# A change to a kernel

A Trainium2 kernel in raw Bass. Each change is traced through the code before it is run; then its result is given, and at the end why.

## The reference

~~~python
import numpy as np
import jax
import jax.numpy as jnp
def _softmax(x, axis=-1):
    return jax.nn.softmax(x, axis=axis)
def _gelu(x):
    return jax.nn.gelu(x, approximate=True)
def _silu(x):
    return jax.nn.silu(x)
def _sigmoid(x):
    return jax.nn.sigmoid(x)
def _layernorm(x, axis=-1, eps=1e-05):
    m = jnp.mean(x, axis=axis, keepdims=True)
    v = jnp.var(x, axis=axis, keepdims=True)
    return (x - m) / jnp.sqrt(v + eps)
def _scatter_add(tgt, idx, src, axis=0):
    return tgt.at[idx].add(src)
def _segment_sum(src, seg, n):
    return jax.ops.segment_sum(src, seg, n)
kernel_name = 'mk_rec_standalone_d1_rec_r8_4c93f6'
def setup_inputs(seed: int=0):
    np.random.seed(seed)
    _w = jnp.asarray
    def _rec_inputs():
        import jax
        import jax.numpy as jnp
        _rk = jax.random.key(seed)
        r_x = jax.random.bernoulli(jax.random.fold_in(_rk, 1), 0.0009984, (1024, 10202)).astype(jnp.float32)
        return r_x
    r_x = _rec_inputs()
    def _L0_rec_setup():
        import jax, jax.numpy as jnp
        import numpy as np
        VOCAB = 10202
        DIM = 32
        BATCH = 512
        key = jax.random.key(seed)
        k1, k2 = jax.random.split(key)
        x = (jax.random.uniform(k1, (BATCH, VOCAB), dtype=jnp.float32) < 0.001).astype(jnp.float32)
        w = jax.random.normal(k2, (VOCAB, DIM), dtype=jnp.float32) * 0.05
        b = jnp.zeros((DIM,), dtype=jnp.float32)
        return {'x': x, 'w': w, 'b': b}
    _L0_rec_all = _L0_rec_setup()
    _L0_rec_in = {k: v for k, v in _L0_rec_all.items() if k in ('w', 'b')}
    del _L0_rec_all
    return {'r_x': r_x, 'L0_rec_w': _L0_rec_in['w'], 'L0_rec_b': _L0_rec_in['b']}
def reference(r_x, L0_rec_w, L0_rec_b):
    import jax
    import jax.numpy as jnp
    def _L0_rec_ref(x, w, b):
        import jax, jax.numpy as jnp
        import numpy as np
        VOCAB = 10202
        DIM = 32
        BATCH = 512
        h = jax.nn.sigmoid(x @ w + b)
        y_pred = jax.nn.sigmoid(h @ w.T)
        return y_pred
    y = _L0_rec_ref(r_x, L0_rec_w, L0_rec_b)
    return y
_drawn_inputs = setup_inputs
def setup_inputs(seed=0):
    import zlib
    import numpy as np
    out = dict(_drawn_inputs(seed))
    spreads = {'L0_rec_b': (0.0, 2.0)}
    factors = {'r_x': 8.0}
    for name, (base, spread) in spreads.items():
        noise = np.random.default_rng([zlib.crc32(name.encode()), seed]).standard_normal(out[name].shape)
        drawn = base * np.exp(spread * noise) if base else spread * noise
        out[name] = jnp.asarray(drawn.astype(out[name].dtype))
    for name, factor in factors.items():
        out[name] = (out[name] * factor).astype(out[name].dtype)
    return out
~~~

## The kernel

This version passes the check below.

~~~python
import concourse.bass as bass
from concourse import mybir
from contextlib import ExitStack
def rec_autoencoder(nc: bass.Bass, x: bass.AP, w: bass.AP, b: bass.AP, y: bass.AP):
    f32 = mybir.dt.float32
    f32r = mybir.dt.float32r
    ALU = mybir.AluOpType
    ACT = mybir.ActivationFunctionType
    ROWS, V = x.shape
    D = w.shape[1]
    P = 128
    GROUPS = P // D
    TILES = ROWS // P
    BLOCKS = -(-V // P)
    LAST = V - (BLOCKS - 1) * P
    ROUND = 4
    ROUNDS = BLOCKS // ROUND
    CHUNK_ROUNDS = 4
    CHUNK = CHUNK_ROUNDS * ROUND * P
    CHUNKS = ROUNDS // CHUNK_ROUNDS
    BANK = 512
    PAIR = 2 * BANK
    PAIRS = -(-V // PAIR)
    BEHIND = 3
    LAG = 2
    SPLIT_AT = 4
    H_COPIES = 2
    TURNED = 4
    FILLS = BLOCKS // ROUND
    FILL_FROM = 6
    assert V > (PAIRS - 1) * PAIR and BLOCKS % (ROUND * CHUNK_ROUNDS) == 0 and ROUNDS == 2 * PAIRS
    x_tiles = x.rearrange("(t p) v -> t p v", p=P)
    y_tiles = y.rearrange("(t p) v -> t p v", p=P)
    def chunk_cols(c):
        return slice(c * CHUNK, min(V, (c + 1) * CHUNK))
    def pair_cols(k):
        return slice(k * PAIR, min(V, (k + 1) * PAIR))
    ctx = ExitStack()
    with ctx:
        def sb(name, shape, dt=f32):
            return ctx.enter_context(nc.sbuf_tensor(name, shape, dt))
        def pb(name, shape):
            return ctx.enter_context(nc.psum_tensor(name, shape, f32))
        def sem(name):
            return ctx.enter_context(nc.semaphore(name))
        x_sb = sb("x_sb", [P, 2 * CHUNKS, CHUNK])
        y_sb = sb("y_sb", [P, CHUNKS, CHUNK])
        w_sb = sb("w_sb", [P, BLOCKS, D])
        w_stack = sb("w_stack", [P, BLOCKS * P], f32r)
        turned = sb("turned", [P, TURNED, ROUND * P])
        quarters = sb("quarters", [P, P])
        h_sb = sb("h_sb", [P, 2, P])
        h_stack = sb("h_stack", [P, 2, P], f32r)
        bias = sb("bias", [P, 1])
        warm = sb("warm", [1, 1])
        ident = sb("ident", [P, P])
        same_d = sb("same_d", [P, P])
        parts = y_sb[:, :, :].rearrange("p a b -> p (a b)").rearrange("p (c g d) -> p c g d", g=GROUPS, d=D)
        turn_ps = [pb(f"turn_ps{i}", [P, BANK]) for i in range(2)]
        sum_ps = [pb(f"sum_ps{i}", [P, BANK]) for i in range(2)]
        logit_ps = [pb(f"logit_ps{i}", [P, PAIR]) for i in range(2)]
        w_loaded = sem("w_loaded")
        w_padded = sem("w_padded")
        bias_loaded = sem("bias_loaded")
        consts_ready = sem("consts_ready")
        pool_step = sem("pool_step")
        part_rounded = sem("part_rounded")
        part_left = sem("part_left")
        parts_copied = sem("parts_copied")
        w_turned = sem("w_turned")
        w_stacked_dve = sem("w_stacked_dve")
        w_stacked_act = sem("w_stacked_act")
        x_loaded = [sem(f"x_loaded{i}") for i in range(2 * CHUNKS)]
        round_turned = sem("round_turned")
        round_copied = sem("round_copied")
        round_summed = sem("round_summed")
        quarters_copied = sem("quarters_copied")
        sum_ready = sem("sum_ready")
        h_ready = sem("h_ready")
        h_split = sem("h_split")
        logits_ready = sem("logits_ready")
        probs_ready = sem("probs_ready")
        stored = [sem(f"stored{i}") for i in range(CHUNKS)]
        def fill_bank(f):
            return logit_ps[f // 2 % 2][:, f % 2 * BANK:(f % 2 + 1) * BANK]
        def fill_stack(f):
            return w_stack[:, f * BANK:(f + 1) * BANK]
        def fills_after(t, r):
            at = ROUNDS * t + r - FILL_FROM - 1
            return [at, at + 1] if at % 2 == 0 and 0 <= at < FILLS else []
        block = ctx.enter_context(nc.Block())
        @block.sync
        def _(sp):
            def load(t, parity, c):
                cols = chunk_cols(c)
                slot = parity * CHUNKS + c
                sp.dma_start(x_sb[:, slot, 0:cols.stop - cols.start],
                             x_tiles[t, :, cols]).then_inc(x_loaded[slot], 16)
            def store(t, k):
                if k % 2:
                    cols = chunk_cols(k // 2)
                    sp.wait_ge(probs_ready, PAIRS * t + k + 1)
                    sp.dma_start(y_tiles[t, :, cols],
                                 y_sb[:, k // 2, 0:cols.stop - cols.start]).then_inc(stored[k // 2], 16)
            def tile_step(t, parity, loads, stores, late_stores):
                for r in range(ROUNDS):
                    if loads and r % CHUNK_ROUNDS == CHUNK_ROUNDS - 1:
                        sp.wait_ge(round_turned, ROUNDS * t + r + 1)
                        load(t + 2, parity, r // CHUNK_ROUNDS)
                    if r % 2:
                        k = r // 2
                        if k < BEHIND and late_stores:
                            store(t - 2, PAIRS - BEHIND + k)
                        if k >= BEHIND and stores:
                            store(t - 1, k - BEHIND)
            for t in range(2):
                for c in range(CHUNKS):
                    load(t, t, c)
            tile_step(0, 0, True, False, False)
            tile_step(1, 1, True, True, False)
            with sp.Fori(0, (TILES - 4) // 2) as i:
                for e in range(2):
                    tile_step(2 * i + 2 + e, e, True, True, True)
            for t in range(TILES - 2, TILES):
                tile_step(t, t % 2, False, True, True)
            for k in range(BEHIND):
                store(TILES - 2, PAIRS - BEHIND + k)
            for k in range(PAIRS):
                store(TILES - 1, k)
            for c in range(CHUNKS):
                sp.wait_ge(stored[c], 16 * TILES)
        @block.gpsimd
        def _(pool):
            steps = [0]
            def step(ins):
                steps[0] += 1
                ins.then_inc(pool_step, 1)
                pool.wait_ge(pool_step, steps[0])
            nc.gpsimd.memset(w_sb[:, BLOCKS - 1, :], 0.0).then_inc(w_padded, 1)
            step(nc.gpsimd.memset(ident[:, :], 0.0))
            step(nc.gpsimd.affine_select(out=ident[:, :], in_=ident[:, :], compare_op=ALU.not_equal, fill=1.0,
                                         base=0, pattern=[[-1, P]], channel_multiplier=1))
            step(nc.gpsimd.memset(same_d[:, :], 0.0))
            for g in range(GROUPS):
                v = same_d[:, :].rearrange("p (g d) -> p g d", d=D)
                ins = nc.gpsimd.affine_select(out=v, in_=v, compare_op=ALU.not_equal, fill=1.0,
                                              base=-g * D, pattern=[[0, GROUPS], [-1, D]], channel_multiplier=1)
                if g < GROUPS - 1:
                    step(ins)
            ins.then_inc(consts_ready, 1)
        @block.scalar
        def _(act):
            def decode(t, k, first):
                cols = pair_cols(k)
                n = cols.stop - cols.start
                act.wait_ge(logits_ready, PAIRS * t + k + 1)
                if not first and k % 2 == 0:
                    act.wait_ge(stored[k // 2], 16 * t)
                at = k % 2 * PAIR
                nc.scalar.activation(y_sb[:, k // 2, at:at + n], logit_ps[k % 2][:, 0:n],
                                     ACT.Sigmoid).then_inc(probs_ready, 1)
            def encode(t, parity):
                act.wait_ge(sum_ready, t + 1)
                for out in (h_sb, h_stack):
                    nc.scalar.activation(out[:, parity, :], sum_ps[parity][:, 0:P], ACT.Sigmoid,
                                         bias=bias[:, 0:1]).then_inc(h_ready, 1)
            def fill(f):
                act.wait_ge(w_turned, f + 1)
                nc.scalar.copy(fill_stack(f), fill_bank(f)).then_inc(w_stacked_act, 1)
            def tile_step(t, parity):
                for k in range(PAIRS):
                    if k == 1:
                        encode(t - 1, parity)
                    if k < BEHIND:
                        decode(t - 2, PAIRS - BEHIND + k, False)
                    else:
                        decode(t - 1, k - BEHIND, False)
            act.dma_start(w_sb[:, 0:BLOCKS - 1, :],
                          w[0:(BLOCKS - 1) * P, :].rearrange("(c p) d -> p c d", p=P)).then_inc(w_loaded, 16)
            act.wait_ge(w_padded, 1)
            act.dma_start(w_sb[0:LAST, BLOCKS - 1, :], w[(BLOCKS - 1) * P:V, :]).then_inc(w_loaded, 16)
            for g in range(GROUPS):
                act.dma_start(bias[g * D:(g + 1) * D, 0:1], b.rearrange("(d o) -> d o", o=1)).then_inc(bias_loaded, 16)
            act.wait_ge(consts_ready, 1)
            nc.scalar.activation(warm[0:1, 0:1], ident[0:1, 0:1], ACT.Sigmoid)
            act.wait_ge(part_rounded, 1)
            nc.scalar.copy(parts[:, :, 2, :], parts[:, :, 0, :]).then_inc(parts_copied, 1)
            act.wait_ge(part_left, 1)
            nc.scalar.copy(parts[:, :, 3, :], parts[:, :, 1, :]).then_inc(parts_copied, 1)
            for r in range(ROUNDS):
                for f in fills_after(0, r)[1:]:
                    fill(f)
            for k in range(PAIRS):
                if k == 1:
                    act.wait_ge(bias_loaded, 16 * GROUPS)
                    encode(0, 0)
                for f in fills_after(1, 2 * k + 1)[1:]:
                    fill(f)
                if k >= BEHIND:
                    decode(0, k - BEHIND, True)
            for k in range(PAIRS):
                if k == 1:
                    encode(1, 1)
                if k < BEHIND:
                    decode(0, PAIRS - BEHIND + k, True)
                else:
                    decode(1, k - BEHIND, False)
            with act.Fori(0, (TILES - 4) // 2) as i:
                for e in range(2):
                    tile_step(2 * i + 3 + e, e)
            tile_step(TILES - 1, TILES % 2)
            decode(TILES - 2, PAIRS - BEHIND, False)
            encode(TILES - 1, (TILES - 1) % 2)
            for k in range(PAIRS - BEHIND + 1, PAIRS):
                decode(TILES - 2, k, False)
            for k in range(PAIRS):
                decode(TILES - 1, k, False)
        @block.vector
        def _(dve):
            def copy_round(t, r, first):
                slot = r % TURNED
                dve.wait_ge(round_turned, ROUNDS * t + r + 1)
                if not (first and r < TURNED):
                    dve.wait_ge(round_summed, ROUNDS * t + r + 1 - TURNED)
                if r < ROUNDS - 1:
                    nc.vector.tensor_copy(turned[:, slot, :], turn_ps[r % 2][:, :]).then_inc(round_copied, 1)
                else:
                    full = (ROUND - 1) * P
                    nc.vector.tensor_copy(turned[:, slot, 0:full], turn_ps[r % 2][:, 0:full])
                    nc.vector.tensor_copy(turned[0:LAST, slot, full:],
                                          turn_ps[r % 2][0:LAST, full:]).then_inc(round_copied, 1)
            def copy_quarters(t, parity, first):
                dve.wait_ge(round_summed, ROUNDS * (t + 1))
                if not first:
                    dve.wait_ge(sum_ready, t)
                nc.vector.tensor_copy(quarters[:, :], sum_ps[parity][:, 0:P]).then_inc(quarters_copied, 1)
            def split_h(t, parity):
                dve.wait_ge(h_ready, H_COPIES * (t + 1))
                low = h_stack[2 * D:4 * D, parity, :]
                nc.vector.tensor_tensor(low, h_sb[2 * D:4 * D, parity, :], low.bitcast(f32),
                                        ALU.subtract).then_inc(h_split, 1)
            def tile_step(t, parity, first):
                for r in range(ROUNDS):
                    copy_round(t, r, False)
                    if r == LAG - 1:
                        copy_quarters(t - 1, 1 - parity, first)
                    if r == SPLIT_AT:
                        split_h(t - 1, 1 - parity)
            def fill(f):
                dve.wait_ge(w_turned, f + 1)
                nc.vector.tensor_copy(fill_stack(f), fill_bank(f)).then_inc(w_stacked_dve, 1)
            for r in range(ROUNDS):
                copy_round(0, r, True)
                if r == LAG - 1:
                    dve.wait_ge(w_loaded, 32)
                    nc.vector.tensor_copy(parts[:, :, 0, :].bitcast(f32r), w_sb[:, :, :]).then_inc(part_rounded, 1)
                    dve.wait_ge(part_rounded, 1)
                    nc.vector.tensor_tensor(parts[:, :, 1, :], w_sb[:, :, :], parts[:, :, 0, :],
                                            ALU.subtract).then_inc(part_left, 1)
                for f in fills_after(0, r)[0:1]:
                    fill(f)
            for r in range(ROUNDS):
                copy_round(1, r, False)
                if r == LAG - 1:
                    copy_quarters(0, 0, True)
                if r == SPLIT_AT:
                    split_h(0, 0)
                for f in fills_after(1, r)[0:1]:
                    fill(f)
            with dve.Fori(0, (TILES - 2) // 2) as i:
                for e in range(2):
                    tile_step(2 * i + 2 + e, e, False)
            copy_quarters(TILES - 1, (TILES - 1) % 2, False)
            split_h(TILES - 1, (TILES - 1) % 2)
        @block.tensor
        def _(pe):
            def turn(t, parity, r):
                bank = turn_ps[r % 2]
                slot = parity * CHUNKS + r // CHUNK_ROUNDS
                for j in range(ROUND):
                    at = (r % CHUNK_ROUNDS * ROUND + j) * P
                    n = P if (r, j) != (ROUNDS - 1, ROUND - 1) else LAST
                    ins = nc.tensor.transpose(bank[0:n, j * P:(j + 1) * P], x_sb[:, slot, at:at + n], ident[:, :])
                ins.then_inc(round_turned, 1)
            def add_round(parity, r):
                for j in range(ROUND):
                    n = P if (r, j) != (ROUNDS - 1, ROUND - 1) else LAST
                    ins = nc.tensor.matmul(sum_ps[parity][j * D:(j + 1) * D, 0:P], w_sb[0:n, ROUND * r + j, :],
                                           turned[0:n, r % TURNED, j * P:(j + 1) * P],
                                           start=(r == 0), stop=(r == ROUNDS - 1))
                ins.then_inc(round_summed, 1)
            def add_quarters(t, parity):
                pe.wait_ge(quarters_copied, t + 1)
                nc.tensor.matmul(sum_ps[parity][:, 0:P], same_d[:, :], quarters[:, :],
                                 start=True, stop=True).then_inc(sum_ready, 1)
            def decode(t, parity, k, free):
                if k == 0:
                    pe.wait_ge(h_split, t + 1)
                if free:
                    pe.wait_ge(probs_ready, PAIRS * t + k - 1)
                cols = pair_cols(k)
                for at in range(cols.start, cols.stop, BANK):
                    n = min(BANK, cols.stop - at)
                    out = logit_ps[k % 2][:, at - cols.start:at - cols.start + n]
                    ins = nc.tensor.matmul(out, h_stack[:, parity, :], w_stack[:, at:at + n], start=True, stop=True)
                ins.then_inc(logits_ready, 1)
            def fill(f):
                if f == 0:
                    pe.wait_ge(part_left, 1)
                    pe.wait_ge(parts_copied, 2)
                if f >= 4:
                    pe.wait_ge(w_stacked_act if f % 2 else w_stacked_dve, f // 2 - 1)
                for j in range(ROUND):
                    lhs = parts[:, f * ROUND + j, :, :].rearrange("p g d -> p (g d)")
                    ins = nc.tensor.transpose(fill_bank(f)[:, j * P:(j + 1) * P], lhs, ident[:, :])
                ins.then_inc(w_turned, 1)
            def round_step(t, parity, use, r, started, reuse):
                if r % CHUNK_ROUNDS == 0:
                    pe.wait_ge(x_loaded[parity * CHUNKS + r // CHUNK_ROUNDS], 16 * use)
                if started or r >= LAG:
                    pe.wait_ge(round_copied, ROUNDS * t + r + 1 - LAG)
                turn(t, parity, r)
                if r >= LAG:
                    if r == LAG and reuse:
                        pe.wait_ge(h_ready, H_COPIES * (t - 1))
                    add_round(parity, r - LAG)
                elif started:
                    add_round(1 - parity, ROUNDS - LAG + r)
                if r == LAG + 1 and started:
                    add_quarters(t - 1, 1 - parity)
            pe.wait_ge(consts_ready, 1)
            for r in range(ROUNDS):
                if r == LAG:
                    pe.wait_ge(w_loaded, 32)
                round_step(0, 0, 1, r, False, False)
                for f in fills_after(0, r):
                    fill(f)
            for r in range(ROUNDS):
                round_step(1, 1, 1, r, True, False)
                for f in fills_after(1, r):
                    fill(f)
                if r % 2 and r // 2 >= BEHIND:
                    if r // 2 == BEHIND:
                        pe.wait_ge(w_stacked_dve, FILLS // 2)
                        pe.wait_ge(w_stacked_act, FILLS // 2)
                    decode(0, 0, r // 2 - BEHIND, r // 2 - BEHIND >= 2)
            with pe.Fori(0, (TILES - 2) // 2) as i:
                for e in range(2):
                    t = 2 * i + 2 + e
                    for r in range(ROUNDS):
                        round_step(t, e, i + 2, r, True, True)
                        if r % 2 and r // 2 < BEHIND:
                            decode(t - 2, e, PAIRS - BEHIND + r // 2, True)
                        if r % 2 and r // 2 >= BEHIND:
                            decode(t - 1, 1 - e, r // 2 - BEHIND, True)
            last = (TILES - 1) % 2
            pe.wait_ge(round_copied, ROUNDS * TILES)
            for r in range(ROUNDS - LAG, ROUNDS):
                add_round(last, r)
            decode(TILES - 2, 1 - last, PAIRS - BEHIND, True)
            add_quarters(TILES - 1, last)
            for k in range(PAIRS - BEHIND + 1, PAIRS):
                decode(TILES - 2, 1 - last, k, True)
            for k in range(PAIRS):
                decode(TILES - 1, last, k, True)
_INS = ['r_x', 'L0_rec_w', 'L0_rec_b']
def kernel(**inputs):
    import numpy as _np
    import concourse.bacc as _bacc
    from concourse import mybir as _mybir
    from concourse.bass_utils import run_bass_kernel_spmd as _run
    nc = _bacc.Bacc("TRN2", target_bir_lowering=False, num_devices=1)
    arrays, args = {}, []
    for name in _INS:
        a = _np.ascontiguousarray(inputs[name])
        arrays[f"in_{name}_dram"] = a
        args.append(nc.dram_tensor(f"in_{name}_dram", a.shape, _mybir.dt.from_np(a.dtype), kind="ExternalInput").ap())
    shape = inputs['r_x'].shape
    args.append(nc.dram_tensor("out_0_dram", shape, _mybir.dt.float32, kind="ExternalOutput").ap())
    rec_autoencoder(nc, *args)
    r = _run(nc, [arrays], core_ids=[0])
    return r.results[0]["out_0_dram"]
~~~

## The check

Each version is built for the chip and then run in the instruction-level simulator with its race detector on. The run must end, and the outputs must be finite and agree with the reference within bounds. A version can fail by a data race, a semaphore race, a deadlock, NaN or inf, wrong values, a read of memory that it has not written, or a refusal by the build. The simulator fills memory that was never written with NaN and refuses most reads of bytes that still belong to an earlier tile.

## Change 1, to the kernel above

~~~diff
--- before.py
+++ after.py
@@ -175,8 +175,8 @@
                         decode(t - 2, PAIRS - BEHIND + k, False)
                     else:
                         decode(t - 1, k - BEHIND, False)
-            act.dma_start(w_sb[:, 0:BLOCKS - 1, :],
-                          w[0:(BLOCKS - 1) * P, :].rearrange("(c p) d -> p c d", p=P)).then_inc(w_loaded, 16)
+            act.dma_start(w_sb[:, 0:BLOCKS - 2, :].rearrange("p (c e) d -> p c (e d)", e=2),
+                          w[0:(BLOCKS - 2) * P, :].rearrange("(c p e) d -> p c (e d)", p=P, e=2)).then_inc(w_loaded, 16)
             act.wait_ge(w_padded, 1)
             act.dma_start(w_sb[0:LAST, BLOCKS - 1, :], w[(BLOCKS - 1) * P:V, :]).then_inc(w_loaded, 16)
             for g in range(GROUPS):
~~~

### Trace

1. The diff has one hunk, in the ScalarE block. The first weight load now writes `w_sb[:, 0:BLOCKS - 2, :]` instead of `0:BLOCKS - 1`, from `w[0:(BLOCKS - 2) * P, :]`. The source is viewed as `"(c p e) d -> p c (e d)"` with e=2 instead of `"(c p) d -> p c d"`. The semaphore `w_loaded` still gets 16. The memset, the tail DMA and every reader are untouched.

2. Sizes: V=10202, D=32 and P=128, so BLOCKS = ceil(10202/128) = 80 and LAST = 10202 − 79·128 = 90. BLOCKS−2 = 78 and ROUNDS = 20. The new source covers rows 0 to 9983, and 9984 = 39·128·2, so the rearrange divides evenly. The view is [128, 39, 64]. In the source, e steps 32 elements and d steps 1, so (e d) merges into one contiguous run of 64 floats. The destination `"p (c e) d -> p c (e d)"` is also [128, 39, 64], with the partition in dim 0 and contiguous runs. Both sides are f32 and no partition step appears in a later dim, which is the DMA partition rule in the Trainium skill's page "DMA: Bandwidth & Descriptors". Each descriptor moves 256 B and the count per engine is far below 65,535. No build refusal is visible here.

3. Does `w_loaded` still reach its waits? Two DMAs each add 16, giving 32. `dve.wait_ge(w_loaded, 32)` and `pe.wait_ge(w_loaded, 32)` both wait for the sum of both, so full completion is required. No deadlock and no partial-count hazard arises.

4. Does the load collide with the pool memset? `nc.gpsimd.memset(w_sb[:, BLOCKS - 1, :], 0.0)` writes block 79. The first DMA now ends at block 77. The second DMA writes `w_sb[0:LAST, BLOCKS - 1, :]`, block 79, after `act.wait_ge(w_padded, 1)`. The writes are disjoint or ordered, so there is no race.

5. Who writes each block of `w_sb`? Blocks 0 to 77 come from the first DMA. Block 79 comes from the memset, then rows 10112 to 10201 into partitions 0 to 89. Block 78 (rows 9984 to 10111) was index BLOCKS−2, the last block of the old range `0:79`; the new range `0:78` leaves it out. `w_sb` appears as a destination only in these three lines, so bytes 78·128 to 79·128 of every partition are never written.

6. Who reads block 78? On VectorE, in tile 0 at r == LAG−1 = 1, after `dve.wait_ge(w_loaded, 32)`: `nc.vector.tensor_copy(parts[:, :, 0, :].bitcast(f32r), w_sb[:, :, :])` reads all 80 blocks, 78 included. The following `tensor_tensor(... w_sb[:, :, :], parts[:, :, 0, :], ...)` reads it again. On TensorE, `add_round(0, 19)` with j=2 reads `w_sb[0:128, 78, :]`, but that comes much later. PE's first add is round 0, which reads blocks 0 to 3, all written. So the VectorE copy is the first reader of the unwritten bytes, on every schedule, since nothing can write them beforehand.

7. What would follow? The unwritten bytes hold NaN in the simulator. They would reach `parts`, then `w_stack` through the fill transposes (f=19 covers blocks 76 to 79), and through `add_round` the sums of every row. The output would turn NaN if the run were not stopped at the read.

8. Is the pair order itself consistent? After the load, `w_sb[p, j]` holds row (j//2)·256 + 2p + j%2. For p=1, j=0 that is row 2. The transpose of x for block j is taken from `x_sb[:, slot, at:at + n]` with `at` stepping P contiguous columns, so partition 1 of block 0 of `turned` holds column 1. The matmul in `add_round` pairs row 2 of w with column 1 of x. The `parts` transposes also leave `w_stack` columns permuted against `pair_cols(k)`, which index y contiguously. No line on the x or y side was permuted to match, so values would be wrong even with block 78 loaded. This shows only at the output comparison, later than step 6.

9. Weighing: two faults are certain. The permutation gives wrong values at the end; the missing block 78 is met early in tile 0 by the VectorE copy into `parts`. The earliest is a read of never-written `w_sb`, which could also be reported as NaN. The forecast is a failure by that read.

Verdict before the run: it reads memory that it has not written, or goes out of bounds (chance of passing: 2 in 100).

### Result

The version read memory that it had not written, or went out of bounds.

~~~text
RuntimeError: Attempt to read data for sbuf tensor w_sb (id: 8) accessed memory that's partially uninitialized
~~~

## Trying a fix

Steps 5 and 6 found this fault: the message's `w_sb` is partially uninitialized in block 78, first read by VectorE's copy into `parts`; `id: 8` is only the tensor's label. The repair must load that block and also mend step 8's pair order at both transposes.

~~~diff
--- before.py
+++ after.py
@@ -84,4 +84,9 @@
         def fill_bank(f):
             return logit_ps[f // 2 % 2][:, f % 2 * BANK:(f % 2 + 1) * BANK]
+        def block_at(v, c, at, n):
+            if c >= BLOCKS - 2:
+                return v[:, at:at + n]
+            at -= c % 2 * P
+            return v[:, at:at + 2 * P].rearrange("p (c e) -> p e c", e=2)[:, c % 2, :]
         def fill_stack(f):
             return w_stack[:, f * BANK:(f + 1) * BANK]
@@ -178,4 +183,5 @@
             act.dma_start(w_sb[:, 0:BLOCKS - 2, :].rearrange("p (c e) d -> p c (e d)", e=2),
                           w[0:(BLOCKS - 2) * P, :].rearrange("(c p e) d -> p c (e d)", p=P, e=2)).then_inc(w_loaded, 16)
+            act.dma_start(w_sb[:, BLOCKS - 2, :], w[(BLOCKS - 2) * P:(BLOCKS - 1) * P, :]).then_inc(w_loaded, 16)
             act.wait_ge(w_padded, 1)
             act.dma_start(w_sb[0:LAST, BLOCKS - 1, :], w[(BLOCKS - 1) * P:V, :]).then_inc(w_loaded, 16)
@@ -253,5 +259,5 @@
                 copy_round(0, r, True)
                 if r == LAG - 1:
-                    dve.wait_ge(w_loaded, 32)
+                    dve.wait_ge(w_loaded, 48)
                     nc.vector.tensor_copy(parts[:, :, 0, :].bitcast(f32r), w_sb[:, :, :]).then_inc(part_rounded, 1)
                     dve.wait_ge(part_rounded, 1)
@@ -281,5 +287,6 @@
                     at = (r % CHUNK_ROUNDS * ROUND + j) * P
                     n = P if (r, j) != (ROUNDS - 1, ROUND - 1) else LAST
-                    ins = nc.tensor.transpose(bank[0:n, j * P:(j + 1) * P], x_sb[:, slot, at:at + n], ident[:, :])
+                    ins = nc.tensor.transpose(bank[0:n, j * P:(j + 1) * P],
+                                              block_at(x_sb[:, slot, :], ROUND * r + j, at, n), ident[:, :])
                 ins.then_inc(round_turned, 1)
             def add_round(parity, r):
@@ -313,5 +320,5 @@
                 for j in range(ROUND):
                     lhs = parts[:, f * ROUND + j, :, :].rearrange("p g d -> p (g d)")
-                    ins = nc.tensor.transpose(fill_bank(f)[:, j * P:(j + 1) * P], lhs, ident[:, :])
+                    ins = nc.tensor.transpose(block_at(fill_bank(f), f * ROUND + j, j * P, P), lhs, ident[:, :])
                 ins.then_inc(w_turned, 1)
             def round_step(t, parity, use, r, started, reuse):
@@ -332,5 +339,5 @@
             for r in range(ROUNDS):
                 if r == LAG:
-                    pe.wait_ge(w_loaded, 32)
+                    pe.wait_ge(w_loaded, 48)
                 round_step(0, 0, 1, r, False, False)
                 for f in fills_after(0, r):
~~~

A third DMA fills block 78, and both waits rise to 48, the sum of all three. For blocks 0 to 77, `block_at` takes every second column of x and writes every second column of the fill bank, so both products match the paired rows; blocks 78 and 79 stay plain. The new risk is a transpose with step 2 on its input or PSUM output being refused or tracked as a race. Fp32 elements make that unlikely. Chance of passing: 87 in 100.

The patched version passed the check.

The run confirms that the patched version passes the simulated check; it was not run on a chip. The patch cures the fault: block 78 is loaded, and each wait counts all three DMAs, which is needed order. It keeps the paired load for blocks 0 to 77; blocks 78 and 79 stay in 128-byte runs. No run tested the load and the two `block_at` transposes apart.

## Why change 1 failed

The deciding rule is the check's own: a version may not read memory that it has not written. A full `w_loaded` count says that the issued loads have landed, not that they cover the tensor. Before the change, blocks 0 to 78 came from the first load and block 79 from the memset and the tail load, so the whole-tensor read was covered.

By the code a chip would be harmed too: 128 rows of weights would be replaced by whatever the SBUF held, in the sums and in the logits (not run).

The trace in hindsight. The forecast was right. Step 5 decided it, by listing the writers of `w_sb`, and step 6 by placing the first whole-tensor read behind `w_loaded`. The result settles the choice left in step 9 between an uninitialized read and NaN.

Step 8's second fault, paired rows of w against contiguous columns of x, is not shown by the failing run, which stopped earlier. The patched version mends it on both sides: `block_at` picks alternate columns of x within each pair of blocks, and puts the transposed weights back in alternate columns of the fill bank, so `w_stack` is in column order again.

To carry over. When a load's range is shortened or regrouped, list every writer of the destination and check that together, and before the read, they cover every byte that any read takes. When the load also reorders rows, check that the operand multiplied with them is reordered alike, and that outputs indexed by those rows are put back in order.
